# A change to a kernel

A Trainium2 kernel in Tile for eight cores. Each change is traced through the code before it is run; then its result is given, and at the end why.

## The inputs

From the reference program:

~~~python
kernel_name = 'mk_seq_preln_d1_jaxref_r8_4159b4'
~~~

The reference program's inputs, by name, type and shape, before any split over the cores:

~~~text
L0_attn_x: bfloat16 [8, 256, 256]
L0_attn_log_decay: bfloat16 [16]
L0_attn_Wq: bfloat16 [256, 256]
L0_attn_Wk: bfloat16 [256, 256]
L0_attn_Wv: bfloat16 [256, 256]
L0_attn_Wo: bfloat16 [256, 256]
L0_attn_Wg1: bfloat16 [256, 16]
L0_attn_Wg2: bfloat16 [16, 256]
L0_attn_norm_w: bfloat16 [256]
L0_ffn_router_w: bfloat16 [256, 8]
L0_ffn_gate_w: bfloat16 [8, 256, 512]
L0_ffn_up_w: bfloat16 [8, 256, 512]
L0_ffn_down_w: bfloat16 [8, 512, 256]
~~~

## The kernel

This version passes the check below.

~~~python
import concourse.bass as bass
from concourse import mybir
BF = mybir.dt.bfloat16
F32 = mybir.dt.float32
F16 = mybir.dt.float16
I32 = mybir.dt.int32
AF = mybir.ActivationFunctionType
ALU = mybir.AluOpType
AX = mybir.AxisListType
EPS = 1e-5
BIG = 16384.0
GROUP = [list(range(8))]
def input_shard_spec():
    return {"L0_attn_x": (("core_a", "core_b", "hbm"), None, None)}
def kernel(tc, ins, outs):
    nc = tc.nc
    V, S, G, T = nc.vector, nc.scalar, nc.gpsimd, nc.tensor
    out = outs[0]
    i = {k[3:]: v for k, v in ins.items()}
    with tc.sbuf_pool(name="sb", bufs=1) as sb, tc.psum_pool(name="ps", bufs=8) as pp, tc.manual_schedule():
        def st(shape, dt, name):
            return sb.tile(shape, dt, name=name)
        reuse = {F32: [], BF: []}
        def pt(dt=F32):
            if reuse[dt]:
                reuse[dt].append(reuse[dt].pop(0))
                return reuse[dt][-1]
            return pp.tile([128, 512 if dt == F32 else 1024], dt, name="ps", tag="ps")
        x = st([128, 2, 256], BF, "x")
        nc.sync.dma_start(out=x[:], in_=i["attn_x"][0].rearrange("(a p) d -> p a d", p=128))
        ldb = st([128, 16], BF, "ldb")
        nc.scalar.dma_start(out=ldb[:], in_=i["attn_log_decay"][:][None, :].broadcast_to([128, 16]))
        def wload(eng, name, cols):
            t = st([128, 2, cols], BF, "w_" + name)
            eng.dma_start(out=t[:], in_=i[name].rearrange("(k p) e -> p k e", p=128))
            return t
        wq = wload(nc.sync, "attn_Wq", 256)
        wk = wload(nc.sync, "attn_Wk", 256)
        wv = st([128, 2, 272], BF, "wv")
        nc.sync.dma_start(out=wv[:, :, 0:256], in_=i["attn_Wv"].rearrange("(k p) e -> p k e", p=128))
        nc.sync.dma_start(out=wv[:, :, 256:272], in_=i["attn_Wg1"].rearrange("(k p) e -> p k e", p=128))
        wg2 = st([48, 256], BF, "wg2")
        g1s = st([48, 256], BF, "g1s")
        G.memset(wg2[:], 0.0)
        G.memset(g1s[:], 0.0)
        for r in (0, 32):
            nc.sync.dma_start(out=wg2[r : r + 16, :], in_=i["attn_Wg2"][:, :])
        wo = wload(nc.sync, "attn_Wo", 256)
        rw = wload(nc.sync, "ffn_router_w", 8)
        nw16 = st([128, 2], BF, "nw16")
        nc.sync.dma_start(out=nw16[:], in_=i["attn_norm_w"].rearrange("(a p) -> p a", a=2))
        gw = st([128, 8, 2, 512], BF, "gw")
        uw = st([128, 8, 2, 512], BF, "uw")
        dw = st([128, 8, 4, 256], BF, "dw")
        for e in range(8):
            nc.sync.dma_start(out=gw[:, e], in_=i["ffn_gate_w"][e].rearrange("(k p) f -> p k f", p=128))
            nc.sync.dma_start(out=uw[:, e], in_=i["ffn_up_w"][e].rearrange("(k p) f -> p k f", p=128))
            nc.sync.dma_start(out=dw[:, e], in_=i["ffn_down_w"][e].rearrange("(k p) f -> p k f", p=128))
        small = dict(allow_small_or_imprecise_dtypes=True)
        onesb = st([128, 512], BF, "onesb")
        V.memset(onesb[:], 1.0)
        scr = st([128, 2], F32, "scr")
        V.memset(scr[:], 0.0)
        def table(func):
            S.activation(scr[:, 1:2], scr[:, 0:1], func)
        def warm(n, cols=512):
            p = pt()
            for _ in range(n):
                T.matmul(p[:, 0:cols], lhsT=onesb[:, 0:128], rhs=onesb[:, 0:cols], start=True, stop=True)
        table(AF.Exp)
        warm(3)
        onesf = st([128, 128], F32, "onesf")
        V.memset(onesf[:], 1.0)
        meanw = st([128, 128], BF, "meanw")
        V.memset(meanw[:], 1.0 / 256.0)
        blk = st([128, 8, 16], F32, "blk")
        V.memset(blk[:], 1.0)
        mhalf = st([128, 2], F32, "mhalf")
        V.memset(mhalf[:], -0.5)
        idb = st([128, 128], BF, "idb")
        G.affine_select(out=idb[:], in_=onesb[:, 0:128], pattern=[[-1, 128]], compare_op=ALU.is_equal, fill=0.0, base=0, channel_multiplier=1)
        dif = st([128, 32], F32, "dif")
        G.iota(dif[:], pattern=[[4, 32]], base=0, channel_multiplier=-1, **small)
        V.tensor_scalar(dif[:], dif[:], -3.0, None, ALU.max)
        c03 = st([128, 4], F32, "c03")
        G.iota(c03[:], pattern=[[1, 4]], base=0, channel_multiplier=0, **small)
        c41 = st([128, 32], F32, "c41")
        G.iota(c41[:], pattern=[[4, 32]], base=1, channel_multiplier=0, **small)
        for c, b in ((1, 0), (-1, 15)):
            G.affine_select(out=blk[:], in_=blk[:], pattern=[[-16 * c, 8], [0, 16]], compare_op=ALU.is_ge, fill=0.0, base=b, channel_multiplier=c)
        idf = st([128, 128], F32, "idf")
        ktz = st([128, 2, 8, 32], F32, "ktz")
        G.memset(ktz[:].rearrange("p a b c -> p (a b c)"), 0.0)
        G.affine_select(out=idf[:], in_=onesf[:], pattern=[[-1, 128]], compare_op=ALU.is_equal, fill=0.0, base=0, channel_multiplier=1)
        vz = st([128, 2, 2, 8, 32], F32, "vz")
        V.memset(vz[:].rearrange("p a b c d -> p (a b c d)"), 0.0)
        xt = st([128, 2, 256], BF, "xt")
        pxt = pt(BF)
        for k in range(2):
            for t in range(2):
                T.transpose(pxt[:, 256 * k + 128 * t : 256 * k + 128 * t + 128], x[:, t, 128 * k : 128 * k + 128], idb[:])
        S.copy(xt[:].rearrange("p a b -> p (a b)"), pxt[:, 0:512])
        def ln_var(srcs, nm):
            mv = st([128, 2, 2], F32, "mv" + nm)
            bs = [st([128, 6], F32, f"bs{nm}{t}") for t in range(2)]
            for t in range(2):
                V.bn_stats(bs[t][:], srcs[t])
            for t in range(2):
                V.bn_aggr(mv[:, t], bs[t][:])
            return mv
        mv1 = ln_var([x[:, 0], x[:, 1]], "1")
        rstd = st([128, 2], F32, "rstd")
        V.tensor_scalar(rstd[:], mv1[:, :, 1], EPS, None, ALU.add)
        ee = st([128, 648], F32, "ee")
        dpa = [ee[:, 0:256].rearrange("p (a b) -> p a b", a=8), ee[:, 320:576].rearrange("p (a b) -> p a b", a=8)]
        dqa = ee[:, 256:320].rearrange("p (a b) -> p a b", a=16)
        qa = ee[:, 576:640].rearrange("p (a b) -> p a b", a=2)
        qb = ee[:, 640:648].rearrange("p (a b) -> p a b", a=2)
        def outer(eng, dst, l, r):
            n, m = dst.shape[1], dst.shape[2]
            eng.tensor_tensor(dst, l.unsqueeze(2).broadcast_to([128, n, m]), r.unsqueeze(1).broadcast_to([128, n, m]), ALU.mult)
        ldm = st([128, 2, 8], F32, "ldm")
        ldc = st([128, 2], F32, "ldc")
        outer(G, dpa[0], ldb[:, 0:8], dif[:])
        G.tensor_tensor(ldm[:], ldb[:].rearrange("p (a b) -> p a b", a=2), blk[:, :, 0].unsqueeze(1).broadcast_to([128, 2, 8]), ALU.mult)
        outer(G, dqa, ldb[:], c03[:])
        G.tensor_tensor(rstd[:], rstd[:], mhalf[:], ALU.pow)
        S.activation(ee[:, 0:320], ee[:, 0:320], AF.Exp)
        outer(V, dpa[1], ldb[:, 8:16], dif[:])
        V.tensor_reduce(ldc[:], ldm[:], AX.X, ALU.add)
        outer(V, qa, ldc[:], c41[:])
        outer(V, qb, ldc[:], c03[:])
        S.activation(ee[:, 320:648], ee[:, 320:648], AF.Exp)
        warm(1)
        pmean = pt()
        for k in range(2):
            T.matmul(pmean[:, 0:256], lhsT=meanw[:], rhs=xt[:, k, :], start=(k == 0), stop=(k == 1))
        xc = st([128, 2, 256], F32, "xc")
        xhi = st([128, 2, 256], BF, "xhi")
        xlo = st([128, 2, 256], BF, "xlo")
        for k in range(2):
            V.tensor_tensor(xc[:, k], xt[:, k], pmean[:, 0:256], ALU.subtract)
            S.copy(xhi[:, k], xc[:, k])
        for k in range(2):
            V.tensor_tensor(xlo[:, k], xc[:, k], xhi[:, k], ALU.subtract)
        table(AF.Silu)
        warm(2)
        pR = pt()
        rb = st([128, 256], F32, "rb")
        for t in range(2):
            T.matmul(pR[:, 128 * t : 128 * t + 128], lhsT=rstd[:, t : t + 1].broadcast_to([128, 128]), rhs=idf[:], start=True, stop=True)
        V.tensor_copy(rb[:], pR[:, 0:256])
        par = st([128, 2], F32, "par")
        V.tensor_reduce(par[:, 0:1], blk[:, 0::2, 0:1].rearrange("p a b -> p (a b)"), AX.X, ALU.add)
        V.tensor_reduce(par[:, 1:2], blk[:, 1::2, 0:1].rearrange("p a b -> p (a b)"), AX.X, ALU.add)
        pq = [pt(), pt()]
        pk = [pt(), pt()]
        def proj_qk(h):
            n = 0
            for k in range(2):
                for xx in (xhi, xlo):
                    for dst, w in ((pq[h], wq), (pk[h], wk)):
                        T.matmul(dst[:, 0:256], lhsT=w[:, k, 128 * h : 128 * h + 128], rhs=xx[:, k, :], start=(n == 0), stop=(n == 3))
                    n += 1
        def proj_tok(dst, w, t):
            n = 0
            for k in range(2):
                for xx in (xhi, xlo):
                    T.matmul(dst, lhsT=xx[:, k, 128 * t : 128 * t + 128], rhs=w[:, k, :], start=(n == 0), stop=(n == 3))
                    n += 1
        proj_qk(0)
        proj_qk(1)
        qT = st([128, 2, 256], F32, "qT")
        ks = st([128, 2, 256], F32, "ks")
        kTm = [st([128, 2, 256], F32, f"kT{j}") for j in range(2)]
        def scale_qk(h):
            V.tensor_tensor(qT[:, h], pq[h][:, 0:256], rb[:], ALU.mult)
            V.tensor_tensor(ks[:, h], pk[h][:, 0:256], rb[:], ALU.mult)
        def silu_qk(h):
            S.activation(qT[:, h], qT[:, h], AF.Silu)
            for j in range(2):
                S.activation(kTm[j][:, h], ks[:, h], AF.Silu, scale=par[:, j : j + 1])
        dm = st([128, 16, 128], F32, "dm")
        def dm_mul(eng, g):
            eng.tensor_tensor(
                dm[:, 2 * g : 2 * g + 2].rearrange("p h (a b) -> p h a b", b=4),
                dpa[g // 4][:, 2 * (g % 4) : 2 * (g % 4) + 2].unsqueeze(3).broadcast_to([128, 2, 32, 4]),
                dqa[:, 2 * g : 2 * g + 2].unsqueeze(2).broadcast_to([128, 2, 32, 4]),
                ALU.mult,
            )
        def dm_sel(g):
            G.affine_select(out=dm[:, 2 * g : 2 * g + 2], in_=dm[:, 2 * g : 2 * g + 2], pattern=[[0, 2], [1, 128]], compare_op=ALU.is_ge, fill=0.0, base=0, channel_multiplier=-1)
        for g in range(4):
            dm_mul(G, g)
            dm_sel(g)
        scale_qk(0)
        silu_qk(0)
        scale_qk(1)
        silu_qk(1)
        for g in range(4, 8):
            dm_mul(V, g)
            dm_sel(g)
        pv = [pt(), pt()]
        proj_tok(pv[0][:, 0:272], wv, 0)
        scd = st([128, 16, 2, 128], F32, "scd")
        sc = {}
        def scores(h):
            sc[h] = [pt() for _ in range(4)]
            for j in range(2):
                for t in range(2):
                    for g in range(4):
                        T.matmul(
                            sc[h][g][:, 256 * j + 128 * t : 256 * j + 128 * t + 128],
                            lhsT=kTm[j][32 * g : 32 * g + 32, h, 128 * t : 128 * t + 128],
                            rhs=qT[32 * g : 32 * g + 32, h, 128 * t : 128 * t + 128],
                            start=True, stop=True, tile_position=(32 * g, 0),
                        )
        def decay(h, g, how):
            hd = 8 * h + 2 * g
            dmb = dm[:, hd : hd + 2].unsqueeze(2).broadcast_to([128, 2, 2, 128])
            s4 = sc[h][g][:].rearrange("p (j a b) -> p j a b", j=2, a=2)
            if how == "copy":
                S.copy(scd[:, hd : hd + 2], s4)
            elif how == "pool":
                G.tensor_tensor(scd[:, hd : hd + 2], scd[:, hd : hd + 2], dmb, ALU.mult)
            else:
                V.tensor_tensor(scd[:, hd : hd + 2], s4, dmb, ALU.mult)
        rx = st([128, 2, 272], BF, "rx")
        ro = st([128, 2, 264], F32, "ro")
        woT = st([128, 2, 256], BF, "woT")
        rcf = st([128, 2, 8], F32, "rcf")
        rm = st([128, 8], F32, "rm")
        blks = st([128, 8], F32, "blks")
        nwh = st([128, 2], F32, "nwh")
        og = st([128, 2, 256], F32, "og")
        sq = st([128, 2, 256], F32, "sq")
        on = st([128, 2, 256], F32, "on")
        rr = st([128, 2, 16], F32, "rr")
        rre = st([128, 2, 16, 16], F32, "rre")
        po = {}
        def o_T(h, *tt):
            if 0 in tt:
                po[h] = pt()
            for t in tt:
                if t == 1:
                    for g in range(4):
                        gs = slice(32 * g, 32 * g + 32)
                        T.matmul(po[h][gs, 128:256], lhsT=smk[gs, 32 * h : 32 * h + 32], rhs=qdT[gs, h], start=True, stop=False, tile_position=(32 * g, 32 * g), skip_group_check=True)
                for j in range(2):
                    for g in range(4):
                        T.matmul(
                            po[h][32 * g : 32 * g + 32, 128 * t : 128 * t + 128],
                            lhsT=vz[:, t, j, 4 * h + g, :],
                            rhs=scd[:, 8 * h + 2 * g + j, t],
                            start=(t == 0 and j == 0), stop=(j == 1), tile_position=(0, 32 * g), skip_group_check=True,
                        )
        def gate_o(h):
            V.scalar_tensor_tensor(og[:, h], th[:, 256 * h : 256 * h + 256], 1.0, po[h][:, 0:256], ALU.add, ALU.mult)
            S.activation(sq[:, h], og[:, h], AF.Square)
        def project(t, h):
            ts = slice(128 * t, 128 * t + 128)
            T.matmul(px[t][:, 0:264], lhsT=on[:, h, ts], rhs=ro[:, h, :], start=False, stop=(h == 1))
        scores(0)
        decay(0, 3, "copy")
        proj_tok(pv[1][:, 0:272], wv, 1)
        pkt = pt()
        proj_tok(pkt[:, 0:256], wk, 0)
        pr = pt()
        for k in range(2):
            T.matmul(pr[:, 0:8], lhsT=onesb[:, 0:128], rhs=rw[:, k, :], start=(k == 0), stop=(k == 1))
        decay(0, 0, "dve")
        g1 = st([128, 2, 16], F32, "g1")
        ktok = st([128, 16, 16], F32, "ktok")
        def silu_v(t):
            vv = pv[t][:, 0:256].rearrange("p (a j c) -> p j a c", a=8, j=2)
            for j in range(2):
                S.activation(vz[:, t, j, :, 16 * j : 16 * j + 16], vv[:, j], AF.Silu, scale=rstd[:, t : t + 1])
            S.activation(g1[:, t], pv[t][:, 256:272], AF.Copy, scale=rstd[:, t : t + 1])
        silu_v(0)
        S.activation(ktok[:], pkt[:, 0:256].rearrange("p (a b) -> p a b", a=16), AF.Silu, scale=rstd[:, 0:1])
        S.activation(rm[:], pr[:, 0:8], AF.Copy, scale=1.0 / 256.0)
        silu_v(1)
        decay(0, 1, "dve")
        decay(0, 2, "dve")
        decay(0, 3, "pool")
        scores(1)
        for j in range(2):
            V.tensor_tensor(ktz[:, j, :, 16 * j : 16 * j + 16], ktok[:, j::2, :], dm[:, j::2, 127:128].broadcast_to([128, 8, 16]), ALU.mult)
        qd = st([128, 2, 128], F32, "qd")
        G.tensor_tensor(
            qd[:].rearrange("p h (a b) -> p h a b", b=4), qa.unsqueeze(3).broadcast_to([128, 2, 32, 4]), qb.unsqueeze(2).broadcast_to([128, 2, 32, 4]), ALU.mult
        )
        pg1 = pt()
        for t in range(2):
            T.transpose(pg1[0:16, 128 * t : 128 * t + 128], g1[:, t], idf[:])
        S.copy(g1s[0:16], pg1[0:16, 0:256])
        decay(1, 3, "copy")
        decay(1, 0, "dve")
        V.tensor_tensor(g1s[32:48], pg1[0:16, 0:256], g1s[0:16], ALU.subtract)
        pkv = pt()
        for h in range(2):
            for g in range(4):
                for j in range(2):
                    T.matmul(
                        pkv[32 * g : 32 * g + 32, 32 * h : 32 * h + 32], lhsT=ktz[:, j, 4 * h + g, :], rhs=vz[:, 0, j, 4 * h + g, :],
                        start=(j == 0), stop=(j == 1), tile_position=(0, 32 * g), skip_group_check=True,
                    )
        smk = st([128, 64], F32, "smk")
        S.copy(smk[:], pkv[:, 0:64])
        o_T(0, 0)
        pg = pt()
        th = st([128, 512], F32, "th")
        for h in range(2):
            T.matmul(pg[:, 256 * h : 256 * h + 256], lhsT=wg2[:, 128 * h : 128 * h + 128], rhs=g1s[:], start=True, stop=True)
        S.activation(th[:], pg[:], AF.Tanh, scale=0.5)
        table(AF.Sqrt)
        qdT = st([128, 2, 128], F32, "qdT")
        V.tensor_tensor(qdT[:], qT[:, :, 128:256], qd[:], ALU.mult)
        decay(1, 3, "pool")
        decay(1, 1, "dve")
        decay(1, 2, "dve")
        G.memset(rx[:, 0, 128:256], 0.0)
        G.memset(rx[:, 1, 0:128], 0.0)
        G.tensor_copy(rx[:, 0, 0:128], idb[:])
        G.tensor_copy(rx[:, 1, 128:256], idb[:])
        G.tensor_tensor(rcf[:], rw[:], rm[:].unsqueeze(1).broadcast_to([128, 2, 8]), ALU.subtract)
        G.tensor_copy(rx[:, :, 256:264], rcf[:])
        G.tensor_tensor(rx[:, :, 264:272], rcf[:], rx[:, :, 256:264], ALU.subtract)
        G.tensor_copy(ro[:, :, 0:256], wo[:])
        o_T(0, 1)
        pw = pt(BF)
        for e in range(2):
            for d in range(2):
                T.transpose(pw[:, 256 * e + 128 * d : 256 * e + 128 * d + 128], wo[:, d, 128 * e : 128 * e + 128], idb[:])
        gate_o(0)
        V.tensor_copy(woT[:].rearrange("p a b -> p (a b)"), pw[:, 0:512])
        V.tensor_scalar(blks[:], blk[:, :, 0], 1.0 / 64.0, None, ALU.mult)
        V.tensor_scalar(nwh[:], nw16[:], 0.5, None, ALU.mult)
        o_T(1, 0, 1)
        gate_o(1)
        w8 = st([128, 8], F32, "w8")
        G.iota(w8[:], pattern=[[-1, 8]], base=8, channel_multiplier=0, **small)
        ut = st([128, 128], BF, "ut")
        G.affine_select(out=ut[:], in_=onesb[:, 0:128], pattern=[[1, 128]], compare_op=ALU.is_gt, fill=0.0, base=0, channel_multiplier=-1)
        eb = st([128, 8], BF, "eb")
        G.iota(eb[:], pattern=[[256, 8]], base=0, channel_multiplier=0, **small)
        G.affine_select(out=eb[:], in_=eb[:], pattern=[[0, 8]], compare_op=ALU.is_equal, fill=0.0, base=0, channel_multiplier=1)
        iov = st([128, 8, 64], F16, "iov")
        G.iota(iov[:], pattern=[[256, 8], [1, 64]], base=0, channel_multiplier=0, **small)
        thr = st([128, 8, 3], F32, "thr")
        G.iota(thr[:], pattern=[[0, 8], [64, 3]], base=64, channel_multiplier=0, **small)
        ovv = st([128, 8, 3], F32, "ovv")
        G.iota(ovv[:], pattern=[[256, 8], [64, 3]], base=64 - int(BIG), channel_multiplier=0, **small)
        ove = st([128, 8, 3], F32, "ove")
        G.iota(ove[:], pattern=[[1, 8], [0, 3]], base=0, channel_multiplier=0, **small)
        one24 = st([128, 24], F32, "one24")
        G.memset(one24[:], 1.0)
        pms = {}
        prb = {}
        def rms_sum(h):
            pms[h] = pt()
            for t in range(2):
                T.matmul(pms[h][:, 8 * t : 8 * t + 8], lhsT=sq[:, h, 128 * t : 128 * t + 128], rhs=blks[:], start=True, stop=True)
        def rms_root(h):
            V.tensor_scalar(rr[:, h], pms[h][:, 0:16], EPS, None, ALU.add)
            V.reciprocal(rr[:, h], rr[:, h])
            S.activation(rre[:, h], rr[:, h].unsqueeze(2).broadcast_to([128, 16, 16]), AF.Sqrt)
        def spread(h):
            prb[h] = pt()
            for t in range(2):
                T.transpose(prb[h][:, 128 * t : 128 * t + 128], rre[:, h, 8 * t : 8 * t + 8].rearrange("p a b -> p (a b)"), idf[:])
        def norm_o(h):
            V.scalar_tensor_tensor(on[:, h], og[:, h], nwh[:, h : h + 1], prb[h][:, 0:256], ALU.mult, ALU.mult)
        rms_sum(0)
        pwr = pt()
        for d in range(2):
            n = 0
            for e in range(2):
                for j in range(2):
                    T.matmul(pwr[:, 8 * d : 8 * d + 8], lhsT=woT[:, e, 128 * d : 128 * d + 128], rhs=rx[:, e, 256 + 8 * j : 264 + 8 * j], start=(n == 0), stop=(n == 3))
                    n += 1
        V.tensor_copy(ro[:, :, 256:264], pwr[:, 0:16].rearrange("p (d e) -> p d e", d=2))
        rms_root(0)
        px = [pt(), pt()]
        def residual(t):
            ts = slice(128 * t, 128 * t + 128)
            for k in range(2):
                T.matmul(px[t][:, 0:264], lhsT=xt[:, k, ts], rhs=rx[:, k, 0:264], start=(k == 0), stop=False)
                T.matmul(px[t][:, 256:264], lhsT=xt[:, k, ts], rhs=rx[:, k, 264:272], start=False, stop=(k == 1), skip_group_check=True)
        rms_sum(1)
        rms_root(1)
        table(AF.Silu)
        residual(0)
        spread(0)
        norm_o(0)
        residual(1)
        spread(1)
        norm_o(1)
        warm(2, 256)
        project(0, 0)
        project(0, 1)
        project(1, 0)
        project(1, 1)
        mv2 = st([128, 2, 2], F32, "mv2")
        bs2 = [st([128, 6], F32, f"bs2{t}") for t in range(2)]
        z = st([128, 2, 8], F32, "z")
        zz = st([128, 2, 8], F32, "zz")
        mz = st([128, 2], F32, "mz")
        ss = st([128, 2], F32, "ss")
        rstd2 = st([128, 2], F32, "rstd2")
        V.tensor_copy(z[:, 0], px[0][:, 256:264])
        V.bn_stats(bs2[0][:], px[0][:, 0:256])
        V.bn_stats(bs2[1][:], px[1][:, 0:256])
        V.bn_aggr(mv2[:, 0], bs2[0][:])
        V.tensor_copy(z[:, 1], px[1][:, 256:264])
        V.bn_aggr(mv2[:, 1], bs2[1][:])
        V.scalar_tensor_tensor(zz[:], z[:], -1.0, z[:], ALU.mult, ALU.max)
        V.tensor_tensor(zz[:], zz[:], z[:], ALU.mult)
        V.tensor_scalar(rstd2[:], mv2[:, :, 1], EPS, None, ALU.add)
        V.tensor_reduce(mz[:], zz[:], AX.X, ALU.max)
        V.tensor_scalar(ss[:], rstd2[:], 306.25, None, ALU.mult)
        G.tensor_tensor(rstd2[:], rstd2[:], mhalf[:], ALU.pow)
        warm(8, 256)
        V.tensor_tensor(mz[:], mz[:], ss[:], ALU.min)
        t8 = st([128, 2, 8], F32, "t8")
        wm = st([128, 2], F32, "wm")
        oh = st([128, 2, 8], BF, "oh")
        for t in range(2):
            V.scalar_tensor_tensor(t8[:, t], zz[:, t], mz[:, t : t + 1], w8[:], ALU.is_ge, ALU.mult)
        V.tensor_reduce(wm[:], t8[:], AX.X, ALU.max)
        nb2 = st([128, 2], F32, "nb2")
        for t in range(2):
            V.tensor_scalar(oh[:, t], w8[:], wm[:, t : t + 1], None, ALU.is_equal)
        V.scalar_tensor_tensor(nb2[:], mv2[:, :, 0], -1.0, rstd2[:], ALU.mult, ALU.mult)
        hb = st([128, 2, 256], BF, "hb")
        x1 = st([128, 2, 256], F32, "x1")
        for t in range(2):
            S.activation(hb[:, t], px[t][:, 0:256], AF.Identity, scale=rstd2[:, t : t + 1], bias=nb2[:, t : t + 1])
        pc = pt()
        for t in range(2):
            c = pc[:, 8 * t : 8 * t + 8]
            T.matmul(c, lhsT=onesb[:, 0:128], rhs=eb[:], start=True, stop=False)
            if t == 1:
                T.matmul(c, lhsT=onesb[:, 0:128], rhs=oh[:, 0], start=False, stop=False)
            T.matmul(c, lhsT=ut[:], rhs=oh[:, t], start=False, stop=True)
        for t in range(2):
            T.matmul(pc[:, 16:24], lhsT=onesb[:, 0:128], rhs=oh[:, t], start=(t == 0), stop=(t == 1))
        warm(4, 256)
        sl = st([128, 2], F32, "sl")
        tr = st([128, 2, 8], F32, "tr")
        for t in range(2):
            V.scalar_tensor_tensor(tr[:, t], pc[:, 8 * t : 8 * t + 8], 0.0, oh[:, t], ALU.add, ALU.mult, accum_out=sl[:, t : t + 1])
        pm = st([128, 2, 704], BF, "pm")
        for c in range(2):
            for t in range(2):
                V.tensor_scalar(pm[:, t, 256 * c : 256 * c + 256], iov[:, 4 * c : 4 * c + 4].rearrange("p a b -> p (a b)"), sl[:, t : t + 1], None, ALU.is_equal)
        fl = st([128, 24], F32, "fl")
        V.tensor_tensor(fl[:].rearrange("p (e r) -> p e r", r=3), pc[:, 16:24].unsqueeze(2).broadcast_to([128, 8, 3]), thr[:], ALU.is_gt)
        xs = st([128, 2, 704], BF, "xs")
        def dispatch(c0, c1):
            w = c1 - c0
            p = pt()
            for d in range(2):
                for t in range(2):
                    T.matmul(p[:, 256 * d : 256 * d + w], lhsT=hb[:, t, 128 * d : 128 * d + 128], rhs=pm[:, t, c0:c1], start=(t == 0), stop=(t == 1))
            S.copy(xs[:, 0, c0:c1], p[:, 0:w])
            V.tensor_copy(xs[:, 1, c0:c1], p[:, 256 : 256 + w])
        pmT = st([128, 7, 256], BF, "pmT")
        page = [(128 * k, 128) for k in range(4)] + [(512 + 64 * c, 64) for c in range(3)]
        def transposes(ks):
            p = pt(BF)
            for q, k in enumerate(ks):
                s0, w = page[k]
                for t in range(2):
                    T.transpose(p[0:w, 256 * q + 128 * t : 256 * q + 128 * t + 128], pm[:, t, s0 : s0 + w], idb[:])
            return p, ks
        def keep(p, ks):
            w = page[ks[0]][1]
            V.tensor_copy(pmT[0:w, ks[0] : ks[-1] + 1].rearrange("p a b -> p (a b)"), p[0:w, 0 : 256 * len(ks)])
        ob = st([128, 3], F32, "ob")
        oe = st([128, 3], F32, "oe")
        oei = st([128, 4], I32, "oei")
        t24 = st([128, 6, 24], F32, "t24")
        rk = st([128, 24], F32, "rk")
        gk = st([128, 24], F32, "gk")
        so = st([128, 2, 3], F32, "so")
        def find(c):
            V.scalar_tensor_tensor(t24[:, 3 + c], gk[:], float(c + 1), ove[:].rearrange("p e r -> p (e r)"), ALU.is_equal, ALU.mult, accum_out=oe[:, c : c + 1])
            V.scalar_tensor_tensor(t24[:, c], gk[:], float(c + 1), ovv[:].rearrange("p e r -> p (e r)"), ALU.is_equal, ALU.mult, accum_out=ob[:, c : c + 1])
        def place(c):
            for t in range(2):
                V.tensor_scalar(so[:, t, c : c + 1], ob[:, c : c + 1], -1.0, sl[:, t : t + 1], ALU.mult, ALU.add)
            V.tensor_scalar(so[:, :, c], so[:, :, c], -BIG, None, ALU.add)
            for t in range(2):
                V.tensor_scalar(pm[:, t, 512 + 64 * c : 576 + 64 * c], iov[:, 0, :], so[:, t, c : c + 1], None, ALU.is_equal)
        dispatch(0, 256)
        V.tensor_tensor_scan(rk[:], one24[:], fl[:], 0.0, ALU.mult, ALU.add)
        dispatch(256, 512)
        V.tensor_tensor(gk[:], rk[:], fl[:], ALU.mult)
        find(0)
        V.tensor_copy(oei[:, 0:1], oe[:, 0:1])
        V.tensor_copy(oei[:, 3:4], rk[:, 23:24])
        pT = transposes([0, 1, 2, 3])
        er = nc.sync.value_load(oei[0:1, 0:1], min_val=0, max_val=7)
        gwo = st([128, 2, 512], BF, "gwo")
        uwo = st([128, 2, 512], BF, "uwo")
        dwo = st([128, 4, 256], BF, "dwo")
        for dst, w in ((gwo, gw), (uwo, uw), (dwo, dw)):
            nc.sync.dma_start(out=dst[:].rearrange("p a b -> p (a b)"), in_=w[:, bass.ds(er, 1)].rearrange("p e a b -> p (e a b)"))
        ys = st([128, 7, 256], BF, "ys")
        def wsel(w, wo_, e):
            return w[:, e] if isinstance(e, int) else wo_[:] if e is None else w[:, bass.ds(e, 1)].rearrange("p e a b -> p (e a) b")
        def gate_up(k, experts):
            pgt = pt()
            pup = pt()
            for dst, w, wo_ in ((pgt, gw, gwo), (pup, uw, uwo)):
                for j, e in enumerate(experts):
                    for m in range(4):
                        for kk in range(2):
                            T.matmul(dst[:, 256 * j + 64 * m : 256 * j + 64 * m + 64], lhsT=wsel(w, wo_, e)[:, kk, 128 * m : 128 * m + 128], rhs=xs[:, kk, page[k][0] + 64 * j : page[k][0] + 64 * j + 64], start=(kk == 0), stop=(kk == 1))
            return pgt, pup
        def act_gate(pgu, n):
            sg = sb.tile([128, 512], BF, name="sg", tag="sg", bufs=3)
            S.activation(sg[:, 0:n], pgu[0][:, 0:n], AF.Silu)
            return sg
        def mul_up(pgu, sg, n):
            hh = sb.tile([128, 512], BF, name="hh", tag="hh", bufs=3)
            V.tensor_tensor(hh[:, 0:n], pgu[1][:, 0:n], sg[:, 0:n], ALU.mult)
            return hh
        def down(k, experts, hh):
            py = pt()
            for m in range(4):
                for j, e in enumerate(experts):
                    T.matmul(py[64 * j : 64 * j + 64, 0:256], lhsT=hh[:, 256 * j + 64 * m : 256 * j + 64 * m + 64], rhs=wsel(dw, dwo, e)[:, m, :], start=(m == 0), stop=(m == 3), tile_position=(0, 64 * j), skip_group_check=True)
            w = 64 * len(experts)
            S.copy(ys[0:w, k], py[0:w, 0:256])
        chunks = [[2 * k, 2 * k + 1] for k in range(4)] + [[None]]
        gu, sg, hh = {}, {}, {}
        def up(k):
            gu[k] = gate_up(k, chunks[k])
            sg[k] = act_gate(gu[k], 256 * len(chunks[k]))
        def mul(k):
            hh[k] = mul_up(gu[k], sg[k], 256 * len(chunks[k]))
        pf = []
        def combine(k):
            w = page[k][1]
            if not pf:
                pf.extend([pt(), pt()])
            for t in range(2):
                T.matmul(pf[t][:, 0:256], lhsT=pmT[0:w, k, 128 * t : 128 * t + 128], rhs=ys[0:w, k], start=(k == 0), stop=(k == 4))
        pb = st([128, 2], F32, "pb")
        up(0)
        up(1)
        for t in range(2):
            S.copy(x1[:, t], px[t][:, 0:256])
        mul(0)
        keep(*pT)
        place(0)
        down(0, chunks[0], hh[0])
        mul(1)
        up(2)
        dispatch(512, 576)
        pT = transposes([4])
        keep(*pT)
        V.tensor_reduce(pb[:], z[:], AX.X, ALU.max)
        V.tensor_tensor(pb[:], pb[:], rstd2[:], ALU.mult)
        V.tensor_scalar(pb[:], pb[:], 17.5, None, ALU.min)
        down(1, chunks[1], hh[1])
        S.activation(pb[:], pb[:], AF.Tanh, scale=0.5)
        up(3)
        mul(2)
        V.tensor_scalar(pb[:], pb[:], 0.5, 0.5, ALU.mult, ALU.add)
        down(2, chunks[2], hh[2])
        up(4)
        mul(3)
        combine(0)
        combine(1)
        down(3, chunks[3], hh[3])
        mul(4)
        combine(2)
        down(4, chunks[4], hh[4])
        combine(3)
        combine(4)
        many = nc.values_load(oei[0:1, 3:4], engines=(mybir.EngineType.PE, mybir.EngineType.Activation, mybir.EngineType.DVE), min_val=0, max_val=3)
        with tc.If(many > 1):
            reuse[F32], reuse[BF] = [pt() for _ in range(4)], [pt(BF)]
            for c in (1, 2):
                find(c)
                V.tensor_copy(oei[:, c : c + 1], oe[:, c : c + 1])
                place(c)
            for c in (1, 2):
                dispatch(512 + 64 * c, 576 + 64 * c)
                keep(*transposes([4 + c]))
                e1 = nc.tensor.value_load(oei[0:1, c : c + 1], min_val=0, max_val=7)
                p2 = gate_up(4 + c, [e1])
                h2 = mul_up(p2, act_gate(p2, 256), 256)
                down(4 + c, [e1], h2)
            for t in range(2):
                p = pt()
                for c in (1, 2):
                    T.matmul(p[:, 0:256], lhsT=pmT[0:64, 4 + c, 128 * t : 128 * t + 128], rhs=ys[0:64, 4 + c], start=(c == 1), stop=(c == 2))
                V.scalar_tensor_tensor(x1[:, t], p[:, 0:256], pb[:, t : t + 1], x1[:, t], ALU.mult, ALU.add)
        ob_t = [st([128, 256], BF, f"ob_t{t}") for t in range(2)]
        every = [st([128, 8, 256], BF, f"every{t}") for t in range(2)]
        for t in range(2):
            V.scalar_tensor_tensor(ob_t[t][:], pf[t][:, 0:256], pb[:, t : t + 1], x1[:, t], ALU.mult, ALU.add)
        with tc.collective(replica_groups=GROUP, shared_outs=[every[0][:], every[1][:]], sems=2) as cc:
            recv = cc.sems
            for t in range(2):
                cc.remote_dma_broadcast_einops(every[t][:], ob_t[t][:], remote_sem=recv[t], repeat="R p f -> S p R f")
            for t in range(2):
                cc.wait_inc(recv[t], 16, acquire=[every[t][:]])
                (nc.sync if t == 0 else nc.scalar).dma_start(out=out.rearrange("r (a p) d -> p a r d", p=128)[:, t], in_=every[t][:])
~~~

## The check

Each version is built for the chip and then run in the instruction-level simulator with its race detector on. The run must end, and the outputs must be finite and agree with the reference within bounds. A version can fail by a data race, a semaphore race, a deadlock, NaN or inf, wrong values, a read of memory that it has not written, or a refusal by the build. The simulator fills memory that was never written with NaN and refuses most reads of bytes that still belong to an earlier tile. Tile gives a tile its slot at its first write; tiles of one tag take their slots in the order in which the code first writes them, while other ready work may be reordered; a deadlock over slots is found when the kernel is built.

## Change 1, to the kernel above

~~~diff
--- before.py
+++ after.py
@@ -1,5 +1,6 @@
 import concourse.bass as bass
 from concourse import mybir
+from concourse.libnrt import PhysicalAddress, get_dma_mask_from_physical, logical_to_physical_core_id
 BF = mybir.dt.bfloat16
 F32 = mybir.dt.float32
 F16 = mybir.dt.float16
@@ -606,8 +607,19 @@
             V.scalar_tensor_tensor(ob_t[t][:], pf[t][:, 0:256], pb[:, t : t + 1], x1[:, t], ALU.mult, ALU.add)
         with tc.collective(replica_groups=GROUP, shared_outs=[every[0][:], every[1][:]], sems=2) as cc:
             recv = cc.sems
-            for t in range(2):
-                cc.remote_dma_broadcast_einops(every[t][:], ob_t[t][:], remote_sem=recv[t], repeat="R p f -> S p R f")
-            for t in range(2):
-                cc.wait_inc(recv[t], 16, acquire=[every[t][:]])
+            for arm in tc.SwitchCoreId([mybir.EngineType.Pool]):
+                rank = arm.logical % 8
+                root = logical_to_physical_core_id(arm.logical - rank, arm.node_id_4, trn_type="TRN2")
+                dst = PhysicalAddress.from_phys(root, node_id=arm.node_id_4)
+                for t in range(2):
+                    cc.remote_dma(
+                        every[t][:, rank], ob_t[t][:], remote_sem=recv[t], pid=dst.pnc, routing_id=dst.rid,
+                        dma_engine_mask=get_dma_mask_from_physical(arm.pa.phys, root),
+                    )
+                if rank == 0:
+                    chip = [logical_to_physical_core_id(arm.logical + r, arm.node_id_4, trn_type="TRN2") for r in range(8)]
+                    total = sum(bin(get_dma_mask_from_physical(c, root)).count("1") for c in chip)
+                    for t in range(2):
+                        cc.wait_inc(recv[t], total, acquire=[every[t][:]])
+            for t in range(2):
                 (nc.sync if t == 0 else nc.scalar).dma_start(out=out.rearrange("r (a p) d -> p a r d", p=128)[:, t], in_=every[t][:])
~~~

### Trace

1. The diff, hunk by hunk.
 - The import adds `PhysicalAddress`, `get_dma_mask_from_physical` and `logical_to_physical_core_id`. No buffer is touched.
 - `remote_dma_broadcast_einops` is removed for t = 0, 1. It used `every[t]` whole, `ob_t[t]` and `recv[t]`.
 - The unconditional `cc.wait_inc(recv[t], 16, acquire=[every[t][:]])` is removed.
 - A `tc.SwitchCoreId([Pool])` loop is added. Each arm sends `ob_t[t]` to `every[t][:, rank]` at address `root`, incrementing `recv[t]`. Only the arm with `rank == 0` waits, for `total`.
 - The output DMAs keep their text, now in their own loop after the switch. No tile, tag, PSUM bank or shape is added.

2. New names. `PhysicalAddress` and its companions come from the import, `arm` from the loop, and `dst`, `chip` and `total` are assigned before use in the same arm. `logical_to_physical_core_id`, `from_phys`, `dst.pnc` and `dst.rid` have bodies that are not printed, so the numbers they return cannot be formed here.

3. Ranks and destinations by hand. With arm.logical = 0, rank = 0 and root is the physical id of logical core 0. With arm.logical = 3, rank = 3 and root is again logical 0. With arm.logical = 7, rank = 7 and root is logical 0. All eight arms therefore compute one destination core. The removed call used `repeat="R p f -> S p R f"`, in which S, the destinations, covers the group: each core's block R landed on each core. The new form has one destination per sender.

4. Shapes of the send. `every[t]` is [128, 8, 256] BF, so `every[t][:, rank]` is [128, 256] BF. `ob_t[t]` is [128, 256] BF. The element type and shape agree, with no cast. For rank 0 the slot covers elements 0 to 255 of each row, for rank 3 elements 768 to 1023, and for rank 7 elements 1792 to 2047. The eight slots are disjoint and fill 2048 elements, so on the root no two senders meet in one byte.

5. Is the source written before it is sent? `ob_t[t]` is written by `V.scalar_tensor_tensor(ob_t[t][:], pf[t][:, 0:256], pb[...], x1[...], ...)` just above, over all 128 partitions and 256 columns. The send names the tile, so the dependency from the Vector write to the Pool queue's send follows from the tile access. Tile generates that semaphore, and this suspicion closes on the named operand.

6. Does the root's count agree with 16? `total` sums the set bits of `get_dma_mask_from_physical(c, root)` over the eight physical ids. Each sender passes the mask for its own pair, `get_dma_mask_from_physical(arm.pa.phys, root)`. If a transfer adds one per engine in its mask, the sum over senders equals `total` term by term, the root's own send included. Two engines per mask would give the removed constant, 16. The helper's body is not shown, but wait and increments are derived from the same function and the same pairs, so they move together. recv[0] and recv[1] are separate, so t = 0 increments cannot meet the t = 1 wait. The Trainium skill's page on DMA warns that an intermediate count says nothing about which bytes have landed. Here the wait is for the full sum, so that warning is met.

7. Is the output DMA on the root behind the wait? `cc.wait_inc(recv[t], total, acquire=[every[t][:]])` names the whole tile, and the SP and ACT DMAs read `every[t][:]` afterwards in program order. The acquire is what ties the Pool wait to those queues. On rank 0 all 2048 elements per partition have landed by then, so the root's output is formed as before.

8. Now rank 3, a middle core. Its arm issues two sends, whose bytes go to logical core 0. `if rank == 0:` is false, so it has no wait and no acquire. Execution leaves the switch and reaches `(nc.sync if t == 0 else nc.scalar).dma_start(out=out.rearrange(...)[:, t], in_=every[t][:])`. That line is outside the `if` and outside the loop over arms, so core 3 executes it too.

9. Who writes `every[t]` in core 3's SBUF? The candidates are few. Its tile is made by `st([128, 8, 256], BF, f"every{t}")` with no memset. The only accesses afterwards are the sends, whose `every[t][:, rank]` is resolved at `dst.pnc` (the root), and the output DMA, which reads. By step 3 no sender targets core 3. Its own block stays in `ob_t[t]` and is not copied into `every[t][:, 3]`. All 2048 elements per partition are unwritten on core 3, and the same holds for ranks 1 to 7.

10. Could the build notice? In the traced program `every[t]` is named as the destination of `remote_dma` and as `shared_outs`, so a slot is given and the later read looks preceded by a write. The printed lines show no builder check that would separate a local from a remote write. The bytes at that address are therefore the NaN fill, and the SP and ACT queues copy them to `out` on seven cores.

11. Could that output go unexamined? `out` is laid out "r (a p) d" with r = 8, and each core writes the whole of it; before the change each core received the whole result for that purpose. Whether the check compares each core's copy or only rank 0's is not printed. The output DMA on seven cores still reads the fill in either case.

12. Remaining places. Deadlock: ranks 1 to 7 wait for nothing in `recv`, and the root's wait is fed by sends that each arm issues before its own wait; rank 0 also sends first. Its own `remote_dma` calls precede `wait_inc` on Pool, so no cycle appears. Their recv semaphores receive no increments from the sends and are not waited on there, so no semaphore race arises.

13. Weighing. The root's path holds: disjoint slots, a full sum, and an acquire before the read. On ranks 1 to 7 the output DMA reads `every[t]`, which nothing writes on that core, on every schedule. Since SBUF that was never written holds NaN, the forecast is NaN reaching those cores' outputs. A report of it as an unwritten read is the near alternative, and a pass is possible only if rank 0's output alone counts.

Verdict before the run: it produces NaN or inf (chance of passing: 17 in 100).

### Result

The version read memory that it had not written, or went out of bounds.

~~~text
concourse.bass_interp.WorkerFailure: Worker process crashed during simulation: 4 (exit code 1), 5 (exit code 1), 7 (exit code 1)
Worker 4 raised RuntimeError: Attempt to read data for sbuf tensor every0_1053 (id: 125) accessed memory that's uninitialized
(The other workers' errors are in this exception's `raised`, and on stderr.)
~~~

## Why change 1 failed

Another version passed the same check. Against the failing version:

~~~diff
--- before.py
+++ after.py
@@ -607,7 +607,7 @@
             V.scalar_tensor_tensor(ob_t[t][:], pf[t][:, 0:256], pb[:, t : t + 1], x1[:, t], ALU.mult, ALU.add)
         with tc.collective(replica_groups=GROUP, shared_outs=[every[0][:], every[1][:]], sems=2) as cc:
             recv = cc.sems
-            for arm in tc.SwitchCoreId([mybir.EngineType.Pool]):
+            for arm in tc.SwitchCoreId([mybir.EngineType.Pool, mybir.EngineType.SP, mybir.EngineType.Activation]):
                 rank = arm.logical % 8
                 root = logical_to_physical_core_id(arm.logical - rank, arm.node_id_4, trn_type="TRN2")
                 dst = PhysicalAddress.from_phys(root, node_id=arm.node_id_4)
@@ -621,5 +621,5 @@
                     total = sum(bin(get_dma_mask_from_physical(c, root)).count("1") for c in chip)
                     for t in range(2):
                         cc.wait_inc(recv[t], total, acquire=[every[t][:]])
-            for t in range(2):
-                (nc.sync if t == 0 else nc.scalar).dma_start(out=out.rearrange("r (a p) d -> p a r d", p=128)[:, t], in_=every[t][:])
+                    for t in range(2):
+                        (nc.sync if t == 0 else nc.scalar).dma_start(out=out.rearrange("r (a p) d -> p a r d", p=128)[:, t], in_=every[t][:])
~~~

On seven of the eight cores, the output DMA reads a tile that nothing there has written. Every arm computes `root` from `arm.logical - rank`, so all sixteen sends (eight cores, t = 0 and 1) push `every[t][:, rank]` into the core of rank 0. No other core's `every[t]` is written: it has no memset, and the core's own block stays in `ob_t[t]`.

The output loop stands after the switch, so every core runs `in_=every[t][:]`. The `wait_inc` under `rank == 0` does not hold the others back. A declared count gates later accesses, and the join pads arms without the count, so ranks 1 to 7 go on to the read. The simulator refuses it: worker 4 on `every0_1053`, with 5 and 7 crashing too. That each worker runs one rank is likely.

The same output lines passed before because `repeat="R p f -> S p R f"` pushed all eight blocks into every core, behind a count of 16.

The repair moves the output DMAs under `if rank == 0:` and adds SP and Activation, the queues that issue them, to the switch. The bad read is gone, a cure. Without that refusal the DMAs would copy whatever bytes `every[t]` held to `out` on seven cores. Whether that spoils the result depends on who reads those copies, which is not printed.

The deciding rule, that a DMA's read of an unwritten SBUF tile is refused, comes from the message and fits the check's list of ways to fail.

The trace in hindsight. The cause was reached, in steps 3, 8 and 9: one destination, an output DMA on all cores, and no writer on seven of them. The predicted form was wrong.

Steps 10 and 13, "copy them to `out` on seven cores" and "NaN reaching those cores' outputs", are false for this run: the read itself was refused.

Step 7, "ties the Pool wait to those queues", is false, since `wait_inc` executes nothing on Pool by default and `acquire=` gates the two DMAs directly. Step 12, "precede `wait_inc` on Pool", has the same error; "wait for nothing in `recv`" and "are not waited on there" are also false, because the DMA after the join waits for the largest count, padded on ranks 1 to 7. Step 1's "Only the arm with `rank == 0` waits" is false in the same way: that arm only declares the count.

Step 6 rested on a helper not printed. Step 11's doubt is moot for this run, since the read stopped it; for the same reason its "still reads the fill in either case" and step 13's "a pass is possible only if rank 0's output alone counts" are false.

To carry over. When a broadcast to all cores becomes a send to one root, check every later read of the receive buffer on the non-root cores, including reads placed after the per-core switch; a wait declared only in the root's arm neither fills that buffer nor stops those reads.
